# A change to a kernel

A Trainium2 kernel in Tile. Each change is traced through the code before it is run; then its result is given, and at the end why.

## The inputs

From the reference program:

~~~python
kernel_name = 'mk_decoder_preln_d2_seqx_r4_3a4373'
~~~

The reference program's inputs, by name, type and shape:

~~~text
x: float32 [16, 112, 256]
ctx_1024: float32 [16, 375, 256]
L0_attn_Wq: float32 [256, 256]
L0_attn_bq: float32 [256]
L0_attn_Wk: float32 [256, 256]
L0_attn_bk: float32 [256]
L0_attn_Wv: float32 [256, 256]
L0_attn_bv: float32 [256]
L0_attn_Wo: float32 [256, 256]
L0_attn_bo: float32 [256]
L0_xattn_W_Q: float32 [256, 256]
L0_xattn_b_Q: float32 [256]
L0_xattn_W_K: float32 [256, 256]
L0_xattn_b_K: float32 [256]
L0_xattn_W_V: float32 [256, 256]
L0_xattn_b_V: float32 [256]
L0_xattn_W_O: float32 [256, 256]
L0_xattn_b_O: float32 [256]
L0_ffn_gate_w: float32 [256, 16]
L0_ffn_gate_b: float32 [16]
L0_ffn_shared_wg: float32 [256, 128]
L0_ffn_shared_wu: float32 [256, 128]
L0_ffn_shared_wd: float32 [128, 256]
L0_ffn_experts_wg: float32 [16, 256, 128]
L0_ffn_experts_wu: float32 [16, 256, 128]
L0_ffn_experts_wd: float32 [16, 128, 256]
L1_attn_W_qkv: float32 [256, 3072]
L1_attn_W_out: float32 [1024, 256]
L1_xattn_g1: float32 [256]
L1_xattn_b1: float32 [256]
L1_xattn_g2: float32 [256]
L1_xattn_b2: float32 [256]
L1_xattn_Wq: float32 [256, 512]
L1_xattn_Wkv: float32 [256, 1024]
L1_xattn_Wout: float32 [512, 256]
L1_xattn_bout: float32 [256]
L1_ffn_router_w: float32 [256, 8]
L1_ffn_router_b: float32 [8]
L1_ffn_w_c_fc: float32 [8, 256, 1024]
L1_ffn_b_c_fc: float32 [8, 1, 1024]
L1_ffn_w_gate: float32 [8, 256, 1024]
L1_ffn_b_gate: float32 [8, 1, 1024]
L1_ffn_w_c_proj: float32 [8, 1024, 256]
L1_ffn_b_c_proj: float32 [8, 1, 256]
~~~

## The kernel

This version passes the check below. Parts that the changes do not touch are left out, as marked.

~~~python
from contextlib import ExitStack
import numpy as np
import concourse.bass as bass
import concourse.tile as tile
from concourse import mybir
from concourse._compat import with_exitstack
F32 = mybir.dt.float32
U32 = mybir.dt.uint32
AF = mybir.ActivationFunctionType
ALU = mybir.AluOpType
AX = mybir.AxisListType
PSUM = bass.MemoryType.PSUM
DRAM = bass.MemoryType.DRAM
B, L, D = 16, 112, 256
# ... lines 15 to 22 left out
E1, CAP, HF = 8, 33, 1024
HB = B // 2
P0 = 12
PB = CAP - P0
NA, NL = P0 * B, PB * B
RANKS = 4
# ... lines 29 to 31 left out
def _constants():
# ... lines 33 to 48 left out
    parts = {
# ... lines 50 to 56 left out
        "before": p[:, None] < np.arange(L)[None, :],
        "ones": np.ones((128, 128)),
        "rev16": rows(E0 - np.arange(E0)),
        "rev8": rows(E1 - np.arange(E1)),
        "io8": rows(np.arange(E1)),
# ... lines 62 to 76 left out
    at, out, o = {}, [], 0
    for name, a in parts.items():
        at[name] = (o, a.shape[1])
        out.append(np.asarray(a, np.float32))
# ... lines 81 to 84 left out
def tile_decoder(ctx: ExitStack, tc: tile.TileContext, t: dict, out: bass.AP):
# ... lines 86 to 88 left out
    cp = pool(ctx, "const", 1)
# ... lines 90 to 95 left out
        return banks.tile([128, 512], F32, tag="B", name="pT")
    mm = nc.tensor.matmul
    def mm_sum(o, terms):
        for i, (l, r) in enumerate(terms):
            mm(o, l, r, start=(i == 0), stop=(i == len(terms) - 1))
    def bcast(ap, n):
        return ap.unsqueeze(len(ap.shape)).to_broadcast(list(ap.shape) + [n])
    def over(ap, n):
        return ap.unsqueeze(1).to_broadcast([ap.shape[0], n, ap.shape[1]])
# ... lines 105 to 107 left out
    early = CONST_AT["before"][0]
# ... lines 109 to 114 left out
    def const(name, p=128):
        o, n = CONST_AT[name]
        return call[:p, o : o + n]
    ident = const("ident")
    ones = const("ones")
# ... lines 120 to 123 left out
    WR = 6144
    w_all = wp.tile([128, 3 * WR], F32, tag="w", name="w_all")
    def load_w(at, parts):
        views, o = [], at
        for w in parts:
# ... lines 129 to 131 left out
            views.append(v)
# ... lines 133 to 184 left out
    def normed(dst, src, mv, r):
        return nc.vector.tensor_scalar(dst, src, mv, r, ALU.subtract, ALU.mult)
    normed_last = []
# ... lines 188 to 190 left out
    def norm_one(lp, b, keep=None, affine=None, dst=None):
        if keep is None:
            mv = sm.tile([L, 2], F32, tag="nmv", name="nmv", bufs=4)
            r = sm.tile([L, 1], F32, tag="nr", name="nr", bufs=4)
        else:
            mv, r = keep[0][:, b, :], keep[1][:, b : b + 1]
        xn = lp.tile([L, D], F32, tag="xn", name="xn", bufs=2) if dst is None else dst
        stats_of(mv, x[:, b, :])
        rstd_pow(r, mv[:, 1:2])
        normed_last[:] = [normed(xn, x[:, b, :], mv[:, 0:1], r)]
        if affine is not None:
            mv2 = sm.tile([L, 2], F32, tag="nmv", name="nmv", bufs=4)
            r2 = sm.tile([L, 1], F32, tag="nr", name="nr", bufs=4)
            stats_of(mv2, xn)
            rstd_pow(r2, mv2[:, 1:2])
            normed(xn, xn, mv2[:, 0:1], r2)
        def to_xnT():
            pt = bank()
            for c in range(2):
                nc.tensor.transpose(pt[:, c * L : (c + 1) * L], xn[:, c * 128 : (c + 1) * 128], ident[:L, :L])
            if affine is None:
                nc.vector.tensor_copy(
                    xnT[:, :, b * L : (b + 1) * L], pt[:, : 2 * L].rearrange("p (c l) -> p c l", l=L)
                )
            else:
                for c in range(2):
                    nc.scalar.activation(
                        xnT[:, c, b * L : (b + 1) * L],
                        pt[:, c * L : (c + 1) * L],
                        AF.Identity,
                        bias=vec(affine[1] + c),
                        scale=vec(affine[0] + c),
                    )
        return to_xnT
    def xT(c, b, n=1):
# ... lines 226 to 233 stand in the diff
            m, at, oh = b1(f"m{k}"), b1(f"at{k}"), bn(f"oh{k}")
            eq = bn("eq")
            nc.vector.tensor_reduce(m, cur, AX.X, ALU.max)
            nc.vector.tensor_tensor(eq, cur, bcast(m, n), ALU.is_equal)
            nc.vector.tensor_tensor(eq, eq, over(rev, nb), ALU.mult)
            nc.vector.tensor_reduce(at, eq, AX.X, ALU.max)
            nc.vector.tensor_tensor(oh, eq, bcast(at, n), ALU.is_equal)
            got.append((oh, m))
            if k == 0:
                cur = bn("rest")
                nc.vector.scalar_tensor_tensor(
                    cur.rearrange("p b n -> p (b n)"),
                    oh.rearrange("p b n -> p (b n)"),
                    -BIG,
                    v.rearrange("p b n -> p (b n)"),
                    ALU.mult,
                    ALU.add,
                )
        return got
    ew = w_all[:, : E0 * 768]
    def load_expert(e):
        for i, n in enumerate(("wg", "wu")):
            v = ew[:, e * 768 : e * 768 + 512].rearrange("p (c n) -> p c n", c=2)
            nc.sync.dma_start(v[:, :, i * 128 : (i + 1) * 128], rows_of(t[f"L0_ffn_experts_{n}"][e]))
        nc.sync.dma_start(ew[:, e * 768 + 512 : (e + 1) * 768], t["L0_ffn_experts_wd"][e])
    w_sh = w_all[:, 2 * WR + 4096 : 2 * WR + 4864]
    for i, n in enumerate(("wg", "wu")):
        nc.sync.dma_start(
            w_sh[:, i * 256 : (i + 1) * 256].rearrange("p (c n) -> p c n", c=2), rows_of(t[f"L0_ffn_shared_{n}"])
        )
    nc.sync.dma_start(w_sh[:, 512:], t["L0_ffn_shared_wd"])
    RW = D + 2
    f0s = ExitStack()
    f0 = pool(f0s, "f0keep", 1)
# ... lines 268 to 273 left out
    def empty_rows():
        nc.gpsimd.memset(fill, 0.0)
        nc.gpsimd.tensor_copy(fill[:, D : D + 1], const("none_id"))
# ... lines 277 to 279 left out
    def swiglu(sp, pg, pu, n):
        sg = sp.tile([128, n], F32, tag=f"sg{n}", name="sg", bufs=3)
        nc.scalar.activation(sg, pg, AF.Silu)
        nc.vector.tensor_tensor(sg, sg, pu, ALU.mult)
        return sg
    AHEAD = (0, 4, 8, 12)
# ... lines 286 to 314 left out
    def k_ahead(i, m):
# ... lines 316 to 318 left out
        mm_sum(pk[:, :S], [(wkv_a[0][:, c, m * 128 : (m + 1) * 128], acTs[i][:, c, :]) for c in range(2)])
        nc.scalar.copy(akv[i][:, m, :], pk[:, :S])
        if m == 3:
            nc.scalar.dma_start(kd[AHEAD[i]], akv[i])
    def v_ahead(i, j):
# ... lines 324 to 330 left out
        mm_sum(pv[:KC, :], [(acTs[i][:, c, j * KC : (j + 1) * KC], wkv_a[0][:, c, 512:]) for c in range(2)])
        nc.scalar.copy(akv[i][:, j, :], pv[:KC, :])
# ... lines 333 to 345 left out
    def take(n):
        for _ in range(n):
            ahead.pop(0)()
# ... lines 349 to 352 left out
    one16 = const("one16")
    kz, qz, va, mx = [], [], [], []
    def x0_buffers(p):
        i = len(kz)
        one = lambda shape, name: p.tile(shape, F32, tag=f"{name}{i}", name=f"{name}{i}")
        kz.append(one([128, NQ, S], "kz"))
        qz.append(one([128, NQ, L], "qz"))
        va.append(one([KC, NKC, 16, 32], "va"))
        mx.append(one([L, NQ, 4, 32], "mx"))
# ... lines 362 to 367 left out
    def spread(dst, src):
# ... lines 369 to 373 left out
        return i_.ins
    cTs, kz_loaded = {}, {}
    def prep_c(b):
        cT = e0.tile([128, 2, S], F32, tag="cT", name="cT", bufs=1)
        for c in range(2):
# ... lines 379 to 383 left out
            nc.scalar.copy(cT[:, c, :], pt[:, :S])
        cTs[b] = cT
    def prep_q(b):
# ... lines 387 to 389 left out
        for hf in range(2):
            mm_sum(
# ... lines 392 to 394 left out
        for hf in range(2):
            nc.vector.tensor_scalar(
                qn[:, hf, :], pq[:, hf * L : (hf + 1) * L], vec(hf), 0.25, ALU.add, ALU.mult
            )
        spread(qz[b % 2], qn)
    def prep_k(b):
        cT = cTs[b]
        kn = e0.tile([128, 2, S], F32, tag="kn", name="kn", bufs=1)
        for hf in range(2):
            pk = bank()
            mm_sum(pk[:, :S], [(xwk[:, c, hf * 128 : (hf + 1) * 128], cT[:, c, :]) for c in range(2)])
            nc.scalar.activation(kn[:, hf, :], pk[:, :S], AF.Identity, bias=vec(2 + hf), scale=1.0)
        kz_loaded[b] = spread(kz[b % 2], kn)
    def prep_v(b):
        cT = cTs.pop(b)
        for j in range(NKC):
            pv = bank()
            mm_sum(pv[:KC, :D], [(cT[:, c, j * KC : (j + 1) * KC], xwv[:, c, :]) for c in range(2)])
# ... lines 413 to 419 left out
    with ExitStack() as ph:
        lp = pool(ph, "a0", 2)
# ... lines 422 to 428 left out
        tok, block = const("tok", L), const("block")
        heads = lambda a: a.rearrange("p (f h) -> p f h", f=2)
        qks, vas, v2s, qss, qfs, kvs, outs, mvs, xns = ({} for _ in range(9))
        kv2 = [l1.tile([128, 2, 2, 144], F32, tag=f"kv{i}", name=f"kv{i}") for i in range(2)]
        for kv in kv2:
            nc.vector.tensor_copy(
                kv[:, :, :, 136:].rearrange("p f s h -> p (f s) h"), over(block[:, 128:], 4)
# ... lines 436 to 443 left out
        def norm0(b):
            mv, r = mvs.pop(b)
            xns[b] = lp.tile([L, D], F32, tag="xn", name="xn", bufs=3)
            normed(xns[b], x[:, b, :], mv[:, 0:1], r)
            nc.gpsimd.tensor_add(x[:, b, :], x[:, b, :], bo2[:, 0, :])
        def norm0_T(b):
            xn = xns.pop(b)
            pt = bank()
            for c in range(2):
                nc.tensor.transpose(pt[:, c * L : (c + 1) * L], xn[:, c * 128 : (c + 1) * 128], ident[:L, :L])
            nc.scalar.copy(xnT[:, :, b * L : (b + 1) * L], pt[:, : 2 * L].rearrange("p (c l) -> p c l", l=L))
        def project0(b):
            pqk, pv = bank(), bank()
            for i, w in enumerate((wq, wk)):
                mm_sum(pqk[:L, i * D : (i + 1) * D], [(xT(c, b), w[:, c, :]) for c in range(2)])
            mm_sum(pv[:L, :D], [(xT(c, b), wv[:, c, :]) for c in range(2)])
# ... lines 460 to 466 left out
            nc.gpsimd.tensor_tensor(qk, qk, bcast(top, 16), ALU.subtract)
            nc.scalar.activation(qkf, qkf, AF.Exp)
            qks[b], vas[b] = qk, va
        def by_place(b):
# ... lines 471 to 479 left out
            nc.vector.tensor_tensor(rs, bcast(tok, 16), over(tot, 2), ALU.mult)
            v2 = lp.tile([L, 2, 2, 136], F32, tag="v2", name="v2")
            nc.scalar.copy(v2[:, :, :, 128:], rs.rearrange("p s (f h) -> p f s h", f=2))
            for s, e in enumerate((nc.vector, nc.gpsimd)):
                e.tensor_tensor(
# ... lines 485 to 487 left out
                    ALU.mult,
                )
            qss[b], v2s[b] = qs, v2
        def features(b):
            qs, v2, qk = qss.pop(b), v2s.pop(b), qks.pop(b)
# ... lines 493 to 499 left out
            nc.scalar.copy(qf.rearrange("p n l -> p (n l)"), pq[:, : 4 * L])
            kv = kv2[b % 2]
            for f in range(2):
# ... lines 503 to 510 left out
                nc.vector.tensor_tensor(
                    kv[:, f, :, :136], pk[:, :272].rearrange("p (s n) -> p s n", s=2), over(block, 2), ALU.mult
                )
            qfs[b] = qf
        def branches(b):
            qf, kv, va = qfs.pop(b), kv2[b % 2], vas.pop(b)
            po, pc = bank(), bank()
            for f in range(2):
                mm_sum(po[:L, f * 144 : (f + 1) * 144], [(qf[:, 2 * f + s, :], kv[:, f, s, :]) for s in range(2)])
            mm(pc[:L, :D], const("comp", L), va, start=True, stop=True)
            o3 = po[:L, :288].rearrange("p (f n) -> p f n", n=144)
            sums = const("sums", L)
# ... lines 523 to 525 left out
            zt = o3[:, :, 128:136]
            nc.vector.tensor_scalar(sq, o3[:, :, 136:], sums[:, 1:2], None, ALU.mult)
            nc.vector.scalar_tensor_tensor(zs[0], sq, EPS_Z, zt, ALU.mult, ALU.max)
            nc.vector.scalar_tensor_tensor(zs[1], sq, sums[:, 0:1], zt, ALU.mult, ALU.add)
# ... lines 530 to 534 left out
            nc.vector.tensor_tensor(
                a[:, 0, :].rearrange("p (f h m) -> p f h m", f=2, m=16),
                o3[:, :, :128].rearrange("p f (h m) -> p f h m", m=16),
                bcast(heads(sh[:, 0, :]), 16),
                ALU.mult,
            )
            nc.vector.tensor_tensor(
                a[:, 1, :].rearrange("p (h m) -> p h m", m=16),
                pc[:L, :D].rearrange("p (h m) -> p h m", m=16),
                bcast(sh[:, 1, :], 16),
                ALU.mult,
# ... lines 546 to 548 left out
        def out_T0(b):
            a = outs.pop(b)
# ... lines 551 to 553 left out
            nc.scalar.copy(attnT[:, :, :, b], pt[:, : 2 * L].rearrange("p (c l) -> p c l", l=L))
# ... lines 555 to 595 left out
    with ExitStack() as ph:
        lp = pool(ph, "x0", 2)
# ... lines 598 to 610 left out
        mvs, xns = {}, {}
# ... lines 612 to 617 left out
        def norm(b, dst=None):
            mv, r = mvs.pop(b)
            xn = lp.tile([L, D], F32, tag="xn", name="xn", bufs=2) if dst is None else dst
            normed(xn, x[:, b, :], mv[:, 0:1], r)
            xns[b] = xn
        def norm_T(b):
            xn = xns.pop(b)
            pt = bank()
            for c in range(2):
                nc.tensor.transpose(pt[:, c * L : (c + 1) * L], xn[:, c * 128 : (c + 1) * 128], ident[:L, :L])
# ... lines 628 to 631 left out
        def scores(b, g):
            ps = [bank() for _ in range(4)]
            for i in range(4):
                r = slice(32 * i, 32 * i + 32)
# ... lines 636 to 646 left out
        def weights(b, g, qm):
            pw = [bank() for _ in range(4)]
            for j in range(NKC):
                for i in range(4):
                    r = slice(32 * i, 32 * i + 32)
# ... lines 652 to 663 left out
        def values(b, g, pr):
# ... lines 665 to 676 left out
            nc.scalar.copy(oqs[b][:, g, :], po[:, :L])
        def divide(b):
            oq = oqs.pop(b)
# ... lines 680 to 686 left out
            nc.vector.tensor_tensor(
                o.rearrange("p (h d) -> p h d", d=16), p3[:, :, :16], bcast(rd, 16), ALU.mult
            )
            os_[b] = o
        def out_T(b):
            o = os_.pop(b)
# ... lines 693 to 696 left out
            nc.scalar.copy(oT, pt[:, : 2 * L].rearrange("p (c l) -> p c l", l=L))
            return oT
        def out_proj(b, oT):
            po = bank()
            mm_sum(po[:L, :D], [(oT[:, c, :], xwo[:, c, :]) for c in range(2)])
            nc.vector.tensor_add(x[:, b, :], x[:, b, :], po[:L, :D])
        def logits(b):
            pl = bank()
            mm_sum(pl[:L, :E0], [(xT(c, b), gate_w[:, c, :]) for c in range(2)])
            nc.vector.tensor_tensor(lg[:, b, :], pl[:L, :E0], gate_b, ALU.add)
        def out0(b):
# ... lines 708 to 713 left out
            mm_sum(po[:L, :D], terms)
            nc.vector.tensor_add(x[:, b, :], x[:, b, :], po[:L, :D])
        E = mybir.EngineType
        with tc.manual_schedule(engines={E.PE, E.DVE, E.Pool, E.SP}):
# ... lines 718 to 738 left out
            for n, (b, g) in enumerate(quads):
# ... lines 740 to 754 left out
                if b:
# ... lines 756 to 761 left out
                    if g == 3:
                        out_proj(b - 1, oT.pop(b - 1))
# ... lines 764 to 802 left out
    with ExitStack() as ph:
        lp = pool(ph, "f0", 2)
        l1 = pool(ph, "f0one", 1)
        one = lambda shape, name: l1.tile(shape, F32, tag=name, name=name)
        def shared_up(g):
            pg, pu = bank(), bank()
            for i, p in enumerate((pg, pu)):
                mm_sum(
# ... lines 811 to 827 left out
        kap.append(pool(ph, "ahead", 2))
        with tc.manual_schedule(engines={mybir.EngineType.PE, mybir.EngineType.DVE}):
# ... lines 830 to 833 left out
            (oh0, v0), (oh1, v1) = top_two(l1, lg, E0, const("rev16", L))
# ... lines 835 to 838 left out
            pc = bank()
            for i in range(2):
                mm(pc[:, i * L : (i + 1) * L], both[:, i * 128 : (i + 1) * 128], ones[:L, :L], start=True, stop=True)
# ... lines 842 to 845 left out
            nc.vector.tensor_copy(cnt.rearrange("p i l -> p (i l)"), pc[:, : 2 * L])
            take(1)
            pr = bank()
            later = const("later").rearrange("p (i n) -> p i n", i=2)
            mm_sum(
                pr[:L, : B * E0],
                [(const("before", L), both)] + [(cnt[:, i, :], later[:, i, :]) for i in range(2)],
            )
            pn = bank()
            mm_sum(pn[:L, :E0], [(cnt[:, i, :], const("same")) for i in range(2)])
# ... lines 856 to 859 left out
            nc.vector.tensor_copy(meta[:, :, :, 0], const("row_id", L).rearrange("p (k b) -> p k b", k=2))
# ... lines 861 to 866 left out
            nc.vector.tensor_tensor(
                nt, over(const("full", L), E0), bcast(pn[:L, :E0], NT // BLK), ALU.is_lt
            )
            nb, sb, end = one([L, E0], "nb"), one([L, E0], "sb"), one([L, E0], "end")
            nc.vector.tensor_reduce(nb, nt, AX.X, ALU.add)
            lo = one([L, E0, E0], "lo")
            nc.vector.tensor_tensor(
                lo, const("lower", L).rearrange("p (e f) -> p e f", f=E0), over(nb, E0), ALU.mult
# ... lines 875 to 877 left out
            nc.vector.scalar_tensor_tensor(
                pos, over(sb, B), float(BLK), pr[:L, : B * E0].rearrange("p (b n) -> p b n", n=E0), ALU.mult, ALU.add
            )
            slots = []
            for k, o in enumerate((oh0, oh1)):
                at, su = one([L, B], f"at{k}"), l1.tile([L, B], U32, tag=f"su{k}", name=f"su{k}")
                nc.vector.tensor_tensor(o, o, pos, ALU.mult)
                nc.vector.tensor_reduce(at, o, AX.X, ALU.add)
                nc.vector.tensor_copy(su, at)
                slots.append(su)
            nc.vector.tensor_add(end, sb, nb)
            eb = l1.tile([1, NB0, E0], F32, tag="eb", name="eb")
            nc.vector.tensor_tensor(
                eb, over(end[:1], NB0), bcast(const("io_blk", 1), E0), ALU.is_le
# ... lines 892 to 894 left out
            nc.vector.tensor_scalar(ebs, ebs, float(E0 - 1), 768.0, ALU.min, ALU.mult)
# ... lines 896 to 899 left out
            def scatter(group, dst, at, src):
# ... lines 901 to 905 left out
                ).ins
                tc.declare_no_dep(i, group=group, reason="rows of their own")
                tc.add_to_no_dep_group(group, i)
                names[group].append(i.name)
            def after_all(group, i):
                for n in names[group]:
                    tc.add_manual_dep(
                        i.ins, n, mybir.DependencyInfo(mybir.DependencyClass.Sync, mybir.DependencyReason.DATA), reason="rows"
# ... lines 914 to 926 left out
        with tc.manual_schedule(engines={mybir.EngineType.PE, mybir.EngineType.DVE}):
            xbs, xTs, cols, acts, aTs = {}, {}, {}, {}, {}
            def fetch(j):
                if j < stop:
# ... lines 931 to 934 left out
                    if j in (12, 17, 22):
                        with tc.issue_after(got.ins):
                            w_qkv.extend(load_w(2 * WR + 2048 * i, [t["L1_attn_W_qkv"][i]]))
# ... lines 938 to 943 left out
            def up(j):
                cols[j] = nc.tensor.value_load(ebi[0:1, j : j + 1], min_val=0, max_val=(E0 - 1) * 768)
                xt = xTs.pop(j)
                pu = bank()
                mm_sum(
# ... lines 949 to 952 left out
            def turn_act(j):
                pt = bank()
                nc.tensor.transpose(pt[:, :BLK], acts.pop(j), ident)
                aTs[j] = lp.tile([128, BLK], F32, tag="aT", name="aT", bufs=3)
                nc.scalar.copy(aTs[j], pt[:, :BLK])
            def down(j):
                xb = xbs.pop(j)
                po = bank()
                mm(po[:, :D], aTs.pop(j), ew[:, bass.ds(cols.pop(j) + 512, D)], start=True, stop=True)
# ... lines 962 to 965 left out
                nc.vector.tensor_scalar(own, xb[:, D : D + 1], 2.0 * NT - 0.5, float(j * BLK), ALU.is_gt, ALU.mult)
# ... lines 967 to 991 left out
    rp = pool(ctx, "route", 1)
# ... lines 993 to 997 left out
    FFN1_W = [t["L1_ffn_w_c_fc"], t["L1_ffn_w_gate"], t["L1_ffn_w_c_proj"]]
    def load_ffn1(n, ks=(0, 1, 2)):
        units = ffn1_units + ffn1_more
        if n >= len(units):
            return
        by_rank, e = units[n]
        o = (n + 1) % 2 * WR
        if 0 in ks:
            w_ffn1[n] = []
            if by_rank:
                ids[e] = nc.sync.value_load(rank_ids[0][0:1, e : e + 1], min_val=0, max_val=E1 - 1)
        for k in ks:
            w = FFN1_W[k]
            c, m = w.shape[1] // 128, w.shape[2]
            at = o + k * 2 * HF
            v = w_all[:, at : at + c * m].rearrange("p (c n) -> p c n", c=c)
            if by_rank:
                nc.sync.dma_start(v, w[bass.ds(ids[e], 1)].rearrange("e (c p) n -> p (e c) n", p=128))
            else:
                nc.sync.dma_start(v, rows_of(w[e]))
            w_ffn1[n].append(v)
    w_ffn1, ids, rank_ids = {}, {}, []
    mv1 = cp.tile([L, B, 2], F32, tag="mv1", name="mv1")
    r1 = cp.tile([L, B], F32, tag="r1", name="r1")
    lg1 = cp.tile([L, B, E1], F32, tag="lg1", name="lg1")
    prob = [cp.tile([L, B], F32, tag=f"prob{k}", name=f"prob{k}") for k in range(2)]
    place = [cp.tile([L, B], F32, tag=f"place{k}", name=f"place{k}") for k in range(2)]
    pos1 = [rp.tile([L, B], F32, tag=f"pos1{k}", name=f"pos1{k}") for k in range(2)]
    exp1 = [rp.tile([L, B], F32, tag=f"exp1{k}", name=f"exp1{k}") for k in range(2)]
    need = rp.tile([L, E1], F32, tag="need", name="need")
    nc.gpsimd.memset(need, 0.0)
    first_in = rp.tile([128, 2, E1, P0, B], F32, tag="first_in", name="first_in")
    more_in = w_all[:, 2 * WR : 2 * WR + 2 * E1 * NL]
    more_at = more_in.rearrange("p (c e s b) -> p c e s b", c=2, e=E1, b=B)
    def logits1(b):
# ... lines 1033 to 1058 stand in the diff
                nc.vector.scalar_tensor_tensor(to, ei, float(CAP), pos, ALU.mult, ALU.add)
                nc.vector.scalar_tensor_tensor(to, to, 1.0, ok, ALU.add, ALU.mult)
                nc.gpsimd.tensor_scalar(kept, pos, float(CAP - 1), None, ALU.min)
        def counts():
            p0, ex = prob[0][:, bs], prob[1][:, bs]
            nc.vector.tensor_sub(ex, v1, v0)
            nc.scalar.activation(ex, ex, AF.Exp)
# ... lines 1066 to 1073 stand in the diff
                nc.vector.tensor_scalar(more, pos1[k][:, bs], P0 - 0.5, None, ALU.is_gt)
                nc.vector.tensor_tensor(tmp, (oh0, oh1)[k], bcast(more, E1), ALU.mult)
# ... lines 1076 to 1082 stand in the diff
        for c in range(2):
# ... lines 1084 to 1090 stand in the diff
        slots = const("slots", L)[:, 1:]
        dm = lp.tile([L, E1 * CAP], F32, tag="dm", name="dm", bufs=2)
        d1 = lp.tile([L, E1 * CAP], F32, tag="d1", name="d1", bufs=1)
        nc.vector.tensor_scalar(d1, slots, place[0][:, b : b + 1], None, ALU.is_equal)
        nc.vector.scalar_tensor_tensor(dm, slots, place[1][:, b : b + 1], d1, ALU.is_equal, ALU.add)
        if xn is None:
            xn = lp.tile([L, D], F32, tag="xn", name="xn", bufs=2)
            normed(xn, x[:, b, :], mv1[:, b, 0:1], r1[:, b : b + 1])
        return dm, xn
    xn15 = w_all[:L, 3 * WR - D :]
    with ExitStack() as ph:
        lp = pool(ph, "a1", 2)
        w_q, w_k, w_v = w_qkv
        bout = lp.tile([L, D], F32, tag="bout", name="bout", bufs=1)
        nc.gpsimd.dma_start(bout, t["L1_xattn_bout"].partition_broadcast(L))
        rows = lambda k: slice(64 * k, 64 * k + 64)
        late = []
        def evac(n, dst, src):
            if n % 2:
                nc.scalar.copy(dst, src)
            else:
                nc.vector.tensor_copy(dst, src)
        def project(oT, w, n_c, b, **ln):
            po = bank()
            mm_sum(po[:L, :D], [(oT[:, c, :], w[:, c, :]) for c in range(n_c)])
            nc.vector.tensor_add(x[:, b, :], x[:, b, :], po[:L, :D])
            late.append(norm_one(lp, b, **ln))
        qk1, v1 = {}, {}
        def pieces1(g):
            p, u = g // 2, g % 2
            def qk_piece(i, m0):
                if (i, m0) == (0, 0):
                    qk1[g] = lp.tile([128, 2, 4, 2 * L], F32, tag="qk", name="qk")
                w = w_q if i == 0 else w_k
                pq = bank()
                for m in range(2):
                    c0 = (4 * u + m0 + m) * 128
                    mm_sum(
# ... lines 1129 to 1137 left out
            def v_piece(i):
# ... lines 1139 to 1141 left out
                mm_sum(pv[:L, :], [(xT(c, 2 * p + i), w_v[:, c, u * 512 : (u + 1) * 512]) for c in range(2)])
# ... lines 1143 to 1146 left out
        def scores1(g, i):
            ps = [bank() for _ in range(2)]
# ... lines 1149 to 1163 left out
            for k in range(2):
                nc.gpsimd.tensor_tensor(pr[:, k], pr[:, k], bcast(den[:, k, :], L), ALU.mult)
# ... lines 1166 to 1204 left out
        def c_piece(b, c):
            if c == 0:
                fetch(own.index(b) + 2)
# ... lines 1208 to 1217 left out
        def k_piece(b, m):
# ... lines 1219 to 1221 left out
            mm_sum(pk[:, :S], [(wkv[:, c, m * 128 : (m + 1) * 128], cTs[b][:, c, :]) for c in range(2)])
            nc.scalar.copy(kTs[b][:, m, :], pk[:, :S])
        def v_piece(b, j):
# ... lines 1225 to 1227 left out
            mm_sum(pv[:KC, :], [(cTs[b][:, c, j * KC : (j + 1) * KC], wkv[:, c, 512:]) for c in range(2)])
            nc.vector.tensor_copy(vs[b][:, j, :], pv[:KC, :])
        def q_piece(g, m):
# ... lines 1231 to 1233 left out
            mm_sum(pq[:, : 2 * L], [(wq[:, c, m * 128 : (m + 1) * 128], xT(c, 2 * g, 2)) for c in range(2)])
            nc.scalar.mul(qTs[g][:, m, :], pq[:, : 2 * L], 0.125)
        def scores(b, u):
            ps = [bank() for _ in range(4)]
# ... lines 1238 to 1250 left out
            for i in range(4):
# ... lines 1252 to 1260 left out
                if i % 2:
                    nc.vector.reciprocal(den[:, i - 1 : i + 1], den[:, i - 1 : i + 1])
                    for n in (i - 1, i):
                        nc.gpsimd.tensor_scalar(pr[:, n, :], pr[:, n, :], den[:, n : n + 1], None, ALU.mult)
# ... lines 1265 to 1298 left out
        def flush(n):
            while len(late) > n:
                late.pop(0)()
        def combine(b):
# ... lines 1303 to 1307 left out
            return i.ins
# ... lines 1309 to 1313 left out
        with tc.manual_schedule(engines={mybir.EngineType.PE}):
            for b in range(4):
                got = combine(b)
                late.append(norm_one(lp, b))
            with tc.issue_after(got):
# ... lines 1319 to 1321 left out
                load_ffn1(0)
            flush(2)
            todo = [f for g in range(G) for f in pieces1(g)]
            do(todo[:9])
            todo = todo[9:] + x1_first
            flush(0)
            pr = scores1(0, 0)
            units = [(g, i) for g in range(G) for i in range(2)]
            for n, (g, i) in enumerate(units):
                nxt = scores1(*units[n + 1]) if n + 1 < len(units) else None
                k = 3 if n < 29 or n == 30 else 1
                if n == 0:
                    do(todo[:k])
                pT = turned1(pr)
                if n < 31:
                    flush(0)
                if n % 2 == 0 and n // 2 + 4 < B:
                    got = combine(n // 2 + 4)
                    late.append(norm_one(lp, n // 2 + 4))
                if n and units[n - 1][0] % 2:
                    b = 2 * (units[n - 1][0] // 2) + units[n - 1][1]
                    project(oT1.pop(b), w_o, 8, b, affine=(4, 6))
                if n == 25:
                    with tc.issue_after(got):
                        fetch(0)
                        fetch(1)
                if n == 30:
                    k_load(0)
                    v_load(0)
                if n:
                    do(todo[:k])
                todo = todo[k:]
                values1(g, i, pT)
                pr = nxt
            do(todo)
# ... lines 1357 to 1371 stand in the diff
                pr = scores(*units[n + 1]) if n + 1 < len(units) else None
                if u == 0:
                    nc.gpsimd.tensor_add(x[:, b, :], x[:, b, :], bout)
                made = b + 1 < B and b + 1 not in AHEAD
                if made and u == 0 and b:
                    c_piece(b + 1, 0)
                    c_piece(b + 1, 1)
                if b + 1 in AHEAD and u == 0:
                    k_load(b + 1)
                    v_load(b + 1)
                if after:
                    after.pop(0)()
                if late and n:
                    flush(0)
                    if b:
                        after.append(lambda b=b - 1: routed(b))
                if u == 0 and b:
                    project(oT2.pop(b - 1), wo, 4, b - 1, keep=(mv1, r1))
                if b % 2 and b + 1 < B:
                    q_piece((b + 1) // 2, 2 * u)
                    q_piece((b + 1) // 2, 2 * u + 1)
                if made:
                    if u == 0:
                        k_piece(b + 1, 0)
                        k_piece(b + 1, 1)
                        v_piece(b + 1, 0)
                    else:
                        v_piece(b + 1, 1)
                        v_piece(b + 1, 2)
                        k_piece(b + 1, 2)
                        k_piece(b + 1, 3)
# ... lines 1403 to 1410 stand in the diff
        lp = pool(ph, "f1", 2)
        l1 = pool(ph, "f1one", 1)
        one = lambda shape, name: l1.tile(shape, F32, tag=name, name=name)
        NJ = HF // 128
        KA, KL = E1 * P0, RANKS * PB
        oT_first = xnT.rearrange("p c n -> p (c n)")[:, : 2 * B * KA].rearrange("p (c b s) -> p c b s", c=2, b=B)
        oT_more = one([128, 2, B, KL], "oT_more")
        units = ffn1_units + ffn1_more
        cols, hTs = {}, {}
        def ranks():
            pn = bank()
            mm(pn[:, :E1], ones[:L, :], need, start=True, stop=True)
            key, rank, ids_f = one([128, E1], "key"), one([128, E1], "rank"), one([128, E1], "ids_f")
            sq = lambda name: one([128, E1, E1], name)
            cmp, at_rank = sq("cmp"), sq("at_rank")
            io8 = const("io8")
            nc.vector.scalar_tensor_tensor(key, pn[:, :E1], float(E1), const("rev8"), ALU.mult, ALU.add)
            nc.vector.tensor_tensor(cmp, over(key, E1), bcast(key, E1), ALU.is_gt)
            nc.vector.tensor_reduce(rank, cmp, AX.X, ALU.add)
            nc.vector.tensor_tensor(at_rank, over(rank, E1), bcast(io8, E1), ALU.is_equal)
            nc.vector.tensor_tensor(cmp, at_rank, over(io8, E1), ALU.mult)
            nc.vector.tensor_reduce(ids_f, cmp, AX.X, ALU.add)
            u = lambda name, w: l1.tile([1, w], U32, tag=name, name=name)
            ids_u, cols_u, n_u = u("ids_u", E1), u("cols_u", E1), u("n_u", 1)
            nc.vector.tensor_copy(ids_u, ids_f[:1])
            nc.vector.tensor_scalar(cols_u, ids_f[:1], float(NL), None, ALU.mult)
            rank_ids.extend((ids_u, cols_u, n_u))
            has = one([1, E1], "has")
            nc.vector.tensor_scalar(has, key[:1], E1 + 0.5, None, ALU.is_gt)
            n_f = one([1, 1], "n_f")
            nc.vector.tensor_reduce(n_f, has, AX.X, ALU.add)
            nc.vector.tensor_copy(n_u, n_f)
            return rank, at_rank
        v_r = one([128, E1, 2 * NJ + 2], "v_r")
        def bias_of(r):
            def part(o, n, at):
                def f():
                    w = l1.tile([128, NJ, E1], F32, tag="vw", name="vw")
                    src = vT[:, at : at + E1 * n].rearrange("p (e j) -> p j e", j=n)
                    nc.vector.tensor_tensor(w[:, :n, :], src, over(ranked[1][:, r, :], n), ALU.mult)
                    nc.vector.tensor_reduce(v_r[:, r, o : o + n], w[:, :n, :], AX.X, ALU.add)
                return f
            return [part(0, NJ, 12), part(NJ, NJ, n_v), part(2 * NJ, 2, v_o)]
        idx = [one([L, B], f"idx{k}") for k in range(2)]
        def first_idx(k):
            lt = one([L, B], "lt")
            nc.vector.scalar_tensor_tensor(idx[k], exp1[k], float(P0), pos1[k], ALU.mult, ALU.add)
            nc.vector.tensor_scalar(lt, pos1[k], P0 - 0.5, None, ALU.is_lt)
            nc.vector.scalar_tensor_tensor(idx[k], idx[k], 1.0, lt, ALU.add, ALU.mult)
        def more_idx(k, group):
            lt, rk, w = one([L, B], "lt"), one([L, B], "rk"), one([L, B, E1], "rkw")
            nc.vector.tensor_tensor(w, over(const("io8", L), B), bcast(exp1[k], E1), ALU.is_equal)
            nc.vector.tensor_tensor(w, w, over(ranked[0][:L], B), ALU.mult)
            nc.vector.tensor_reduce(rk, w, AX.X, ALU.add)
            nc.vector.scalar_tensor_tensor(idx[k], rk, float(PB), pos1[k], ALU.mult, ALU.add)
            nc.vector.tensor_scalar(lt, pos1[k], P0 - 0.5, None, ALU.is_gt)
            nc.vector.scalar_tensor_tensor(idx[k], idx[k], float(P0 - 1 + group * KL), lt, ALU.subtract, ALU.mult)
        def share_jobs(to, width, made):
            slots = const("slots", L)[:, 1 : width + 1]
            at = {}
            def shares(g, k):
                w = lp.tile([L, 4, KA], F32, tag=f"share{k}", name=f"share{k}")
                at[g, k] = w[:, :, :width]
                bs = slice(4 * g, 4 * g + 4)
                nc.vector.tensor_tensor(at[g, k], over(slots, 4), bcast(idx[k][:, bs], width), ALU.is_equal)
                nc.vector.tensor_tensor(at[g, k], at[g, k], bcast(prob[k][:, bs], width), ALU.mult)
            def both(g):
                nc.vector.tensor_add(at[g, 0], at[g, 0], at[g, 1])
            def turned(g):
                pt = bank()
                for i in range(4):
                    nc.tensor.transpose(pt[:width, i * L : (i + 1) * L], at[g, 0][:, i, :], ident[:L, :L])
                nc.scalar.copy(to[:width, 4 * g : 4 * g + 4, :].rearrange("p b l -> p (b l)"), pt[:width, : 4 * L])
            jobs = [lambda k=k: made(k) for k in range(2)]
            for g in range(B // 4):
                jobs += [lambda g=g: shares(g, 0), lambda g=g: shares(g, 1), lambda g=g: both(g)]
                jobs.append(lambda g=g: turned(g))
            return jobs
        def hidden(n, j):
            by_rank, e = units[n]
            wf, wg, _ = w_ffn1[n]
# ... lines 1492 to 1506 left out
            ps = [bank() for _ in range(2)]
            for p, w in zip(ps, (wf, wg)):
                mm_sum(p[:, :N], [(w[:, c, j * 128 : (j + 1) * 128], rhs(c)) for c in range(2)])
# ... lines 1510 to 1512 left out
            nc.vector.scalar_tensor_tensor(hT[:, j, :N], ps[0][:, :N], bias[0], gt[:, :N], ALU.add, ALU.mult)
# ... lines 1514 to 1516 left out
        def outputs(n):
            by_rank, e = units[n]
            wo, hT = w_ffn1[n][2], hTs.pop(n)
            N = NL if by_rank else NA
            for m in range(2):
                po = bank()
                mm_sum(po[:, :N], [(wo[:, j, m * 128 : (m + 1) * 128], hT[:, j, :N]) for j in range(NJ)])
                if by_rank:
                    dst = oT_more[:, m, :, e % RANKS * PB : (e % RANKS + 1) * PB]
                    bias = v_r[:, e, 2 * NJ + m : 2 * NJ + m + 1]
                else:
                    dst, bias = oT_first[:, m, :, e * P0 : (e + 1) * P0], vec(v_o + 2 * e + m)
                nc.scalar.activation(
                    dst, po[:, :N].rearrange("p (s b) -> p b s", b=B), AF.Identity, bias=bias, scale=1.0
                )
        got = {}
        def turn_rows(oT, width, g):
            pt = bank()
            for i in range(2):
                for m in range(2):
                    o = (2 * i + m) * 128
                    nc.tensor.transpose(pt[:width, o : o + 128], oT[:, m, 2 * g + i, :], ident)
            got[g] = lp.tile([KA, 2, D], F32, tag="rows", name="rows", bufs=4)
            (nc.scalar.copy if g % 2 else nc.vector.tensor_copy)(
                got[g][:width].rearrange("p i d -> p (i d)"), pt[:width, : 2 * D]
            )
        def add_rows(share_T, width, g):
            rows = got.pop(g)
            po = bank()
            for i in range(2):
                mm(po[:L, i * D : (i + 1) * D], share_T[:width, 2 * g + i, :], rows[:width, i, :], start=True, stop=True)
            xb = x[:, 2 * g : 2 * g + 2, :].rearrange("p b d -> p (b d)")
            nc.vector.tensor_add(xb, xb, po[:L, :])
        def store(g):
            for i, e in enumerate((nc.sync, nc.scalar)):
                e.dma_start(out[2 * g + i], x[:, 2 * g + i, :])
        share_first, share_more = one([KA, B, L], "share_first"), one([KA, B, L], "share_more")
        G2 = B // 2
        def all_rows(oT, share_T, width, last=None):
            for g in range(G2 + 2):
                if g < G2:
                    turn_rows(oT, width, g)
                if g > 1:
                    add_rows(share_T, width, g - 2)
# ... lines 1561 to 1585 stand in the diff
                jobs += bias_of(r)
            jobs += share_jobs(share_more, KL, lambda k: more_idx(k, 0))
            for n in range(len(ffn1_units) + 1):
                last = n == len(ffn1_units)
                if n:
                    load_ffn1(n + 1, (0, 1)) if n + 1 < len(ffn1_units) else None
                for j in range(1 if last else NJ):
                    if not last:
                        hidden(n, j)
                    if j == 0 and n:
                        outputs(n - 1)
                        load_ffn1(n + 1, (2,)) if n + 1 < len(ffn1_units) else None
                    if jobs:
                        jobs.pop(0)()
                    if n == len(ffn1_units) - 1 and j > 1:
                        for g in ((j - 2,) if j < 6 else (2 * j - 8, 2 * j - 7)):
                            turn_rows(oT_first, KA, g)
                            if g > 1:
                                add_rows(share_first, KA, g - 2)
            for g in range(G2 - 2, G2):
                add_rows(share_first, KA, g)
            all_rows(oT_more, share_more, KL, store)
        n_ranks = nc.values_load(rank_ids[2][0:1, 0:1], min_val=0, max_val=E1)
        with tc.If(n_ranks > RANKS):
            with tc.manual_schedule(engines={mybir.EngineType.DVE, mybir.EngineType.PE}):
                for r in range(RANKS, E1):
                    for f in bias_of(r):
                        f()
                for f in share_jobs(share_more, KL, lambda k: more_idx(k, 1)):
                    f()
                for i in range(len(ffn1_more)):
                    n = len(ffn1_units) + i
                    load_ffn1(n)
                    for j in range(NJ):
                        hidden(n, j)
                    outputs(n)
                all_rows(oT_more, share_more, KL, store)
# ... lines 1623 to 1643 left out
~~~

## The check

Each version is built for the chip and then run in the instruction-level simulator with its race detector on. The run must end, and the outputs must be finite and agree with the reference within bounds. A version can fail by a data race, a semaphore race, a deadlock, NaN or inf, wrong values, a read of memory that it has not written, or a refusal by the build. The simulator fills memory that was never written with NaN and refuses most reads of bytes that still belong to an earlier tile. Tile gives a tile its slot at its first write; tiles of one tag take their slots in the order in which the code first writes them, while other ready work may be reordered; a deadlock over slots is found when the kernel is built.

## Change 1, to the kernel above

~~~diff
--- before.py
+++ after.py
@@ -226,8 +226,8 @@
         return xnT[:, c, b * L : (b + n) * L]
     def top_two(lp, v, n, rev):
         nb = v.shape[1]
-        bn = lambda name: lp.tile([L, nb, n], F32, tag=f"tt_{name}", name=name, bufs=1)
-        b1 = lambda name: lp.tile([L, nb], F32, tag=f"tt_{name}", name=name, bufs=1)
+        bn = lambda name: lp.tile([L, max(nb, 4), n], F32, tag=f"tt_{name}", name=name, bufs=1)[:, :nb]
+        b1 = lambda name: lp.tile([L, max(nb, 4)], F32, tag=f"tt_{name}", name=name, bufs=1)[:, :nb]
         got = []
         cur = v
         for k in range(2):
@@ -1033,26 +1033,27 @@
         pl = bank()
         mm_sum(pl[:L, :E1], [(xT(c, b), router_w[:, c, :]) for c in range(2)])
         nc.vector.tensor_tensor(lg1[:, b, :], pl[:L, :E1], router_b, ALU.add)
-    def route1(lp, q):
-        bs = slice(4 * q, 4 * q + 4)
+    def route1(lp, b0, nb):
+        bs = slice(b0, b0 + nb)
+        EB = nb * E1
         (oh0, v0), (oh1, v1) = top_two(lp, lg1[:, bs, :], E1, const("rev8", L))
         oh = [o.rearrange("p b n -> p (b n)") for o in (oh0, oh1)]
         def places():
             pc = bank()
             before = const("before", L)
-            mm_sum(pc[:L, : 4 * E1], [(before, oh[0])])
-            mm_sum(pc[:L, 4 * E1 : 8 * E1], [(before, oh[1]), (ones[:L, :L], oh[0])])
-            b1 = lambda name: lp.tile([L, 4], F32, tag=f"rt_{name}", name=name, bufs=1)
-            tmp = lp.tile([L, 4, E1], F32, tag="rt_tmp", name="tmp", bufs=1)
+            mm_sum(pc[:L, :EB], [(before, oh[0])])
+            mm_sum(pc[:L, EB : 2 * EB], [(before, oh[1]), (ones[:L, :L], oh[0])])
+            b1 = lambda name: lp.tile([L, 4], F32, tag=f"rt_{name}", name=name, bufs=1)[:, :nb]
+            tmp = lp.tile([L, 4, E1], F32, tag="rt_tmp", name="tmp", bufs=1)[:, :nb]
             for k in range(2):
                 pos, ok = b1(f"pos{k}"), b1(f"ok{k}")
                 o3 = (oh0, oh1)[k]
                 kept, ei = pos1[k][:, bs], exp1[k][:, bs]
                 nc.vector.tensor_tensor(
-                    tmp, o3, pc[:L, 4 * k * E1 : 4 * (k + 1) * E1].rearrange("p (b n) -> p b n", n=E1), ALU.mult
+                    tmp, o3, pc[:L, k * EB : (k + 1) * EB].rearrange("p (b n) -> p b n", n=E1), ALU.mult
                 )
                 nc.vector.tensor_reduce(pos, tmp, AX.X, ALU.add)
-                nc.vector.tensor_tensor(tmp, o3, over(const("io8", L), 4), ALU.mult)
+                nc.vector.tensor_tensor(tmp, o3, over(const("io8", L), nb), ALU.mult)
                 nc.vector.tensor_reduce(ei, tmp, AX.X, ALU.add)
                 nc.vector.tensor_scalar(ok, pos, CAP - 0.5, None, ALU.is_lt)
                 to = place[k][:, bs]
@@ -1066,8 +1067,8 @@
             nc.vector.tensor_scalar(p0, ex, 1.0, None, ALU.add)
             nc.vector.reciprocal(p0, p0)
             nc.vector.tensor_mul(ex, ex, p0)
-            b1 = lambda name: lp.tile([L, 4], F32, tag=f"rt_{name}", name=name, bufs=1)
-            tmp = lp.tile([L, 4, E1], F32, tag="rt_tmp", name="tmp", bufs=1)
+            b1 = lambda name: lp.tile([L, 4], F32, tag=f"rt_{name}", name=name, bufs=1)[:, :nb]
+            tmp = lp.tile([L, 4, E1], F32, tag="rt_tmp", name="tmp", bufs=1)[:, :nb]
             sums = lp.tile([L, E1], F32, tag="rt_sums", name="sums", bufs=1)
             for k in range(2):
                 more = b1(f"more{k}")
@@ -1076,7 +1077,7 @@
                 nc.vector.tensor_reduce(sums, tmp.rearrange("p b n -> p n b"), AX.X, ALU.add)
                 nc.vector.tensor_add(need, need, sums)
         return places, counts
-    def dispatch1(lp, b, made=None):
+    def dispatch1(lp, b, made=None, copies=(nc.vector.tensor_copy, nc.scalar.copy)):
         if made is None:
             return dispatch1(lp, b, slot_rows(lp, b))
         dm, xn = made
@@ -1084,7 +1085,7 @@
             pe = bank()
             mm(pe[:, : E1 * CAP], xn[:, c * 128 : (c + 1) * 128], dm, start=True, stop=True)
             src = pe[:, : E1 * CAP].rearrange("p (e s) -> p e s", s=CAP)
-            copy = nc.scalar.copy if c else nc.vector.tensor_copy
+            copy = copies[c]
             copy(first_in[:, c, :, :, b], src[:, :, :P0])
             copy(more_at[:, c, :, :, b], src[:, :, P0:])
     def slot_rows(lp, b, xn=None):
@@ -1357,15 +1358,20 @@
             pr = scores(0, 0)
             project(oT1.pop(B - 1), w_o, 8, B - 1, affine=(4, 6))
             after = []
+            ENDS = (2, 6, 10, 14, 15)
+            done = []
             def routed(b):
+                done.append(b)
                 logits1(b)
-                if b % 4 == 3:
-                    q = b // 4
-                    places, counts = route1(rp, q)
-                    after.append(places)
-                    if q < B // 4 - 1:
-                        after.extend(lambda b=b: dispatch1(lp, b) for b in range(4 * q, 4 * q + 4))
-                    after.append(counts)
+                if b in ENDS:
+                    q = ENDS.index(b)
+                    b0 = ENDS[q - 1] + 1 if q else 0
+                    places, counts = route1(rp, b0, b + 1 - b0)
+                    if b < B - 1:
+                        after.append(lambda: (places(), counts()))
+                        after.extend(lambda b=b: dispatch1(lp, b) for b in range(b0, b + 1))
+                    else:
+                        after.extend((places, counts))
             units = [(b, u) for b in range(B) for u in range(2)]
             for n, (b, u) in enumerate(units):
                 pT = turned(pr)
@@ -1403,8 +1409,7 @@
                 values(b, u, pT)
         project(oT2.pop(B - 1), wo, 4, B - 1, keep=(mv1, r1), dst=xn15)
         load_ffn1(1)
-        after.append(lambda: routed(B - 1))
-        while len(after) > 1:
+        while B - 2 not in done or len(after) > 2:
             after.pop(0)()
     cstack.close()
     with ExitStack() as ph:
@@ -1561,25 +1566,23 @@
                     if last:
                         last(g - 2)
         with tc.manual_schedule(engines={mybir.EngineType.DVE, mybir.EngineType.PE}):
+            two = {}
+            for b in (B - 3, B - 2):
+                two[b] = lp.tile([L, D], F32, tag="xn", name="xn", bufs=2)
+                with tc.issue_after(normed_last[0].ins):
+                    nc.gpsimd.tensor_scalar(
+                        two[b], x[:, b, :], mv1[:, b, 0:1], r1[:, b : b + 1], ALU.subtract, ALU.mult
+                    )
+            made = {b: slot_rows(lp, b, two[b]) for b in (B - 3, B - 2)}
             late.pop(0)()
-            xns = {}
-            with tc.issue_after(normed_last[0].ins):
-                for b in range(B - 4, B - 1):
-                    xns[b] = lp.tile([L, D], F32, tag="xn", name="xn", bufs=3)
-                    nc.gpsimd.tensor_scalar(
-                        xns[b], x[:, b, :], mv1[:, b, 0:1], r1[:, b : b + 1], ALU.subtract, ALU.mult
-                    )
-            xns[B - 1] = xn15
-            after.pop(0)()
-            while len(after) > 1:
-                after.pop(0)()
-            made = {b: slot_rows(lp, b, xns[b]) for b in (B - 4, B - 3)}
-            for b in range(B - 4, B):
-                dispatch1(lp, b, made.pop(b))
-                if b + 2 < B:
-                    made[b + 2] = slot_rows(lp, b + 2, xns[b + 2])
+            routed(B - 1)
+            _, _, places, counts = after
+            dispatch1(lp, B - 3, made[B - 3], (nc.scalar.copy,) * 2)
+            places()
+            dispatch1(lp, B - 2, made[B - 2], (nc.scalar.copy,) * 2)
+            dispatch1(lp, B - 1, slot_rows(lp, B - 1, xn15))
             ranked = []
-            jobs = [after.pop(0)] + share_jobs(share_first, KA, first_idx)
+            jobs = [counts] + share_jobs(share_first, KA, first_idx)
             jobs.insert(4, lambda: ranked.extend(ranks()))
             jobs[5:5] = bias_of(0)
             for r in range(1, RANKS):
~~~

### Trace

1. The diff, hunk by hunk.
- `top_two`: `tt_*` tiles are allocated at `max(nb, 4)` columns and sliced `[:, :nb]`; `bufs=1`.
- `route1(lp, b0, nb)`: `bs = slice(b0, b0 + nb)`, `EB = nb * E1`; touches `pc` columns and the `rt_*` tiles, sliced to `nb`.
- `counts`: `rt_more*` and `rt_tmp` sliced to `nb`.
- `dispatch1`: new argument `copies` picks the engine per `c`.
- `routed`: groups end at `ENDS = (2, 6, 10, 14, 15)`; list `done`; `places` and `counts` run as one job ahead of the dispatches, except for b = 15.
- Drain after the unit loop: `while B - 2 not in done or len(after) > 2`; `routed(B - 1)` is no longer queued.
- f1 phase: tiles `two[13]`, `two[14]` (tag `xn`, `bufs=2`), `made`, `routed(15)`, unpacking of `after`, three dispatches, `jobs` starts with `counts`.

2. Shapes. Groups are 0..2, 3..6, 7..10, 11..14 and 15, so `nb` = 3, 4, 4, 4, 1 and all 16 rows are routed once. Layer 0 calls `top_two(l1, lg, E0, ...)` with `lg` indexed by b up to 16, so `max(16, 4)` = 16 and the slice is whole. With `nb` = 3 or 1, does `oh.rearrange("p b n -> p (b n)")` stay contiguous? The slice keeps the leading `nb` of 4 blocks of 8 elements, giving 24 or 8 adjacent elements. `v` is `lg1[:, bs, :]`, adjacent likewise. Every read of these tiles goes through the sliced view, so columns `nb..3` are never read unwritten.

3. PSUM in `places`. Columns `[:EB]` and `[EB:2*EB]` are 0..23/24..47 for `nb` = 3 and 0..7/8..15 for `nb` = 1. The first group is one matmul, complete in issue order before the second group's `start=True`. The Trainium skill, "PSUM — Partial Sum Buffer", says such a start clears the written-bits of the bank and leaves the data, so the first group's values survive. The count runs over tokens within each (b, expert) column, so regrouping b leaves the values unchanged.

4. The `after` queue by hand. Units are n = 2b + u. Each unit pops one job, then, if `late` is non-empty, flushes and appends `routed(b - 1)`. `project(..., b - 1)` at u = 0 fills `late`, so the append happens at n = 2b + 1. R(k) = `routed(k)` is appended at n = 2k + 3. Notation: PC = places plus counts, d = dispatch.
- n=3 appends R0; n=4 pops R0; n=6 pops R1; n=8 pops R2, queue [PC, d0, d1, d2].
- n=9 PC, +R3; 10 d0; 11 d1, +R4; 12 d2; 13 R3, +R5; 14 R4; 15 R5, +R6.
- 16 R6, queue [PC, d3, d4, d5, d6]; 17 PC, +R7; 18 d3; 19 d4, +R8; 20 d5; 21 d6, +R9; 22 R7; 23 R8, +R10; 24 R9.
- 25 R10 appends [PC, d7..d10], then +R11; 26 PC; 27 d7, +R12; 28 d8; 29 d9, +R13; 30 d10; 31 R11, +R14.
The loop ends with [R12, R13, R14].

5. The drain. 14 is not in `done`: R12, R13, R14 pop; R14 appends [PC, d11, d12, d13, d14], length 5. PC, d11, d12 pop and the loop stops at [d13, d14]. In f1, `routed(15)` does `after.extend((places, counts))`, giving four items, and `_, _, places, counts = after` unpacks. The two discarded jobs are d13 and d14, whose closures hold the closed a1 pool; they are never called, and the explicit dispatches of 13, 14, 15 replace them. All 16 dispatches are issued once.

6. Does a `bufs=1` tag get rewritten while a later job still reads the earlier tile? After `top_two` itself, `tt_oh0/oh1`, `tt_m0/m1` of a group are read only in `places` and `counts`. PC runs at n=9 before R6 (n=16), n=17 before R10 (n=25), n=26 before R14, and in the drain before R15. `rt_tmp` is written in `places`, then afresh in `counts`, after the last read of the first tile. No slot cycle forms.

7. Writers before readers. `slot_rows(b)` reads `place[k][:, b]`. In f1, `made` for 13 and 14 reads columns written by the PC of group 11..14 in the drain (step 5). `slot_rows(lp, 15, xn15)` follows `places()` of group 15. `mv1`, `r1` columns 13 and 14 were written by `project(..., keep=(mv1, r1))` at n=28 and n=30. `logits1(15)` reads `xT(c, 15)`, written by `late.pop(0)()`, the line before; `late` then holds only the entry of the final `project`, since n=31 flushed. `xn15` is written by `normed` in that `project`. `first_idx` reads `pos1`, `exp1`, complete after `places()`; `prob[:, 15]` and the last add to `need` come from `counts`, job 0, ahead of `ranks` at index 4.

8. Slots in f1. `xn`: two tiles, two slots, read by the matmuls of dispatch 13 and 14; `slot_rows` allocates none because `xn` is passed. `dm` (`bufs=2`): dm13, dm14 take both slots; dm15 is written after dispatch 13 is issued, whose matmuls free a slot. `d1` (`bufs=1`): d1(13) is read by dm13 before d1(14) is written; d1(15) follows dm14. In the fixed DVE order: slot_rows 13, 14, to_xnT copy, logits add, `top_two`, `places`, slot_rows 15. In the fixed PE order: transposes, logits, dispatch 13, places, dispatch 14, dispatch 15. PE's dispatch 13 needs dm13, earlier on DVE; DVE's dm15 needs dispatch 13, which depends on nothing later on DVE. Banks of dispatches 13 and 14 are freed by ScalarE copies. The bank count is in lines left out; in the dispatches, `places` and the logits, each bank's readers are issued right after its writer, so none of these is held across a later allocation.

9. Operands and `issue_after`. The GpSimd `tensor_scalar` reads `x`, `mv1`, `r1` and writes `two[b]`, all SBUF, float32. `normed_last[0]` is a VectorE instruction; only a GpSimd instruction is traced inside the block, so `issue_after` adds no edge and cannot close a cycle. `nc.scalar.copy` reads PSUM `src` of shape [128, 8, 12] or [128, 8, 21] into strided SBUF, legal for ScalarE; both copies from one bank now sit on one engine, so no two engines read it.

10. `more_at` aliases `w_all[:, 12288:17664]` (2·8·336 = 5376 columns); `xn15` is columns 18176..18431, disjoint. The first dispatch moves to n=10, from n=12 under the old queue (R3 at n=10, places at 11, d0 at 12). Which weights of this phase lie in that region is decided by the `load_w` calls left out; `w_qkv` at `2 * WR + 2048 * i` is read only before and in the earlier loop. Both positions lie in the same loop, and `wo`, `wq`, `wkv` are read up to its end, after old d0 as well, so an overlap with them would have corrupted the passing version's later units. Two units earlier adds no overlap.

11. Space: `xn` in f1 falls from 3 slots to 2; routing tags keep their sizes.

12. Forecast. No fault follows from the printed lines. The riskiest new access is `slot_rows(lp, b, two[b])` reading `place` for 13 and 14 before `routed(15)`; it is closed by `while B - 2 not in done or len(after) > 2`, which runs the PC of group 11..14 and leaves exactly two jobs. The version is expected to pass.

Verdict before the run: it passes the check (chance of passing: 85 in 100).

### Result

The version passed the check. It also gave the right result on a Trainium2 chip.

## Why change 1 passed

A near version deadlocked:

~~~text
DeadlockException: Deadlock detected!
Tile m0_14999 (needed by I-15003, InstTensorReduce from kernel.py::236) is waiting for a slot of tag 'tt_m0' of pool 'route' (bufs=1); all of that tag's slots are held by m0_14890.
If the tiles on a line above must be live at the same time, raise bufs= for their tag or give some of them another tag.
  line 1642, in kernel: with tile.TileContext(nc) as tc:
~~~

From that version to this one:

~~~diff
--- before.py
+++ after.py
@@ -1368,8 +1368,9 @@
                     b0 = ENDS[q - 1] + 1 if q else 0
                     places, counts = route1(rp, b0, b + 1 - b0)
-                    after.append(places)
                     if b < B - 1:
+                        after.append(lambda: (places(), counts()))
                         after.extend(lambda b=b: dispatch1(lp, b) for b in range(b0, b + 1))
-                    after.append(counts)
+                    else:
+                        after.extend((places, counts))
             units = [(b, u) for b in range(B) for u in range(2)]
             for n, (b, u) in enumerate(units):
@@ -1409,5 +1410,5 @@
         project(oT2.pop(B - 1), wo, 4, B - 1, keep=(mv1, r1), dst=xn15)
         load_ffn1(1)
-        while B - 2 not in done or len(after) > 3:
+        while B - 2 not in done or len(after) > 2:
             after.pop(0)()
     cstack.close()
@@ -1576,5 +1577,5 @@
             late.pop(0)()
             routed(B - 1)
-            _, _, counts_a, places, counts_b = after
+            _, _, places, counts = after
             dispatch1(lp, B - 3, made[B - 3], (nc.scalar.copy,) * 2)
             places()
@@ -1582,7 +1583,7 @@
             dispatch1(lp, B - 1, slot_rows(lp, B - 1, xn15))
             ranked = []
-            jobs = [counts_a, counts_b] + share_jobs(share_first, KA, first_idx)
-            jobs.insert(5, lambda: ranked.extend(ranks()))
-            jobs[6:6] = bias_of(0)
+            jobs = [counts] + share_jobs(share_first, KA, first_idx)
+            jobs.insert(4, lambda: ranked.extend(ranks()))
+            jobs[5:5] = bias_of(0)
             for r in range(1, RANKS):
                 jobs += bias_of(r)
~~~

The fragile place is the lifetime of the single-slot `tt_*` tiles once the last group is routed alone. `counts` reads `v0`, the `m0` tile that `top_two` allocates with `bufs=1` under tag `tt_m0`. The deciding rule is Tile's, named by the message: when all of a tag's slots are held, a new tile of that tag gets a slot only when a holder's last access is done.

In the near version `counts` was queued behind the dispatches, and the drain stopped at three jobs. `counts_a` of group 11..14 therefore ran in `jobs`, after `routed(B - 1)`. The first write of the new `m0`, `nc.vector.tensor_reduce(m, cur, AX.X, ALU.max)`, waited for the only slot. The holder, the `m0` of group 11..14 (every earlier group's `counts` leaves the queue before the next `top_two`), had its reader `tensor_sub(ex, v1, v0)` later in the VectorE order that `manual_schedule` fixes. The build reported m0_14999 waiting on m0_14890 and gave no program.

This version queues `lambda: (places(), counts())` ahead of the dispatches. `while B - 2 not in done or len(after) > 2` pops that job, then the dispatches of 11 and 12. Every reader of the group's `tt_*` tiles is thus issued before `routed(B - 1)`. The two jobs left are the dispatches of 13 and 14, which the explicit calls replace.

The trace in hindsight. Step 6 decided it, resting on the queue run of steps 4 and 5: each group's `places` and `counts` precede the next `top_two`. Step 5 is false in "whose closures hold the closed a1 pool": the lambdas look up the name `lp` when called, and the f1 phase rebinds it; this is harmless, since the two jobs are never called. Step 8's "each bank's readers are issued right after its writer" holds in the printed lines of the dispatches, `places` and the logits; the bank count was left out. The "now" of step 9 is wrong: `pe = bank()` stands inside the loop over `c`, so both copies from one bank were on one engine before the change too. Step 10 rested on left-out `load_w` calls. The result settles that, and the bank count. Step 12 named the `place` read as riskiest; the near version shows the `tt_m0` slot was the risk, closed by the same drain plus the merged job.

To carry over. When a deferred job is moved across another call of the helper that allocates its `bufs=1` tiles, check that its last read is issued before that call's first write of the same tag, above all on an engine under `manual_schedule`.
